# A change to a kernel

A Trainium2 kernel in raw Bass. Each change is traced through the code before it is run; then its result is given, and at the end why.

## The inputs

From the reference program:

~~~python
kernel_name = 'mk_xattn_ffn_d4_seqx_r8_7de162'
~~~

The reference program's inputs, by name, type and shape:

~~~text
x: float32 [16, 64, 256]
ctx_2048: float32 [16, 64, 256]
L0_xattn_w: float32 [256]
L0_xattn_u: float32 [256]
L0_ffn_W_gate: float32 [16, 256]
L0_ffn_W_qkv: float32 [768, 256]
L1_xattn_wq: float32 [256, 256]
L1_xattn_bq: float32 [256]
L1_xattn_wkv: float32 [512, 256]
L1_xattn_bkv: float32 [512]
L1_xattn_wp: float32 [256, 256]
L1_xattn_bp: float32 [256]
L1_ffn_input2: float32 [256, 256]
L1_ffn_scale: float32 []
L1_ffn_scale1: float32 []
L2_ffn_w_gate_up: float32 [2048, 256]
L2_ffn_w_proj: float32 [256, 1024]
L3_ffn_gate_w: float32 [8, 256]
L3_ffn_w1: float32 [8, 896, 256]
L3_ffn_w2: float32 [8, 256, 896]
L3_ffn_w3: float32 [8, 896, 256]
~~~

## The kernel

This version passes the check below. Parts that the changes do not touch are left out, as marked.

~~~python
from contextlib import ExitStack
import concourse.bass as bass
from concourse import mybir
F32 = mybir.dt.float32
BF16 = mybir.dt.bfloat16
I32 = mybir.dt.int32
U32 = mybir.dt.uint32
ALU = mybir.AluOpType
ACT = mybir.ActivationFunctionType
AX = mybir.AxisListType
P = 128
B, T, D = 16, 64, 256
N = B * T
NT = N // P
KC = D // P
H = 16
HD = D // H
HC = P // HD
NEG = -1e38
MASKED = -1e30
MAGIC = 1.5 * 2.0 ** 23
DH = 8
UNITS = N // DH
TU = P // DH
RING = 4
BEHIND = 13
F8_MAX = 448.0
ONES_BF16 = 0x3F803F80
F32_EPS = 2.0 ** -23
H6 = 4 * D
GROUP = 64
# ... lines 32 to 37 stand in the diff
        self.eng, self.sem, self.n = eng, sem, 0
    def link(self, ins):
        self.n = self.n + 1
        ins.then_inc(self.sem, 1)
        self.eng.wait_ge(self.sem, self.n)
def program(nc, x, ctx_2048, ctx_channels, L0_xattn_w, L0_xattn_u, L0_ffn_W_gate, L0_ffn_W_qkv, L1_xattn_wq, L1_xattn_bq,
            L1_xattn_wkv, L1_xattn_bkv, L1_xattn_wp, L1_xattn_bp, L1_ffn_input2, L1_ffn_scale, L1_ffn_scale1,
            L2_ffn_w_gate_up, L2_ffn_w_proj, L3_ffn_gate_w, L3_ffn_experts, out):
    with ExitStack() as ctx:
        def sb(name, shape, dt=F32):
            return ctx.enter_context(nc.sbuf_tensor(name, shape, dt))
        def sem(name):
            return ctx.enter_context(nc.semaphore(name))
        class Signals(dict):
            def __init__(self, stage):
                self.stage = stage
            def __missing__(self, name):
                self[name] = sem(self.stage + name)
                return self[name]
        X = sb("X", [P, NT * D])
        XN = sb("XN", [P, NT * D])
        ident = sb("ident", [P, P])
        identb = sb("identb", [P, P], BF16)
        stats = sb("stats", [P, NT * 6])
        meanvar = sb("meanvar", [P, NT * 2])
        vareps = sb("vareps", [P, NT])
        rstd = sb("rstd", [P, NT])
        half_neg = sb("half_neg", [P, NT])
        WORDS = 8 * 21 * 256
        region = sb("region", [P, WORDS])
        top = [WORDS]
        def carve(*shape, dt=F32, at=None):
# ... lines 70 to 72 left out
            words = n if dt in (F32, I32, U32) else (n + 1) // 2
# ... lines 74 to 76 left out
            assert at >= 0, "the shared region is full"
# ... lines 78 to 88 left out
        def ps(b, lo=0, hi=512):
            return bank[b // 2][:, 512 * (b % 2) + lo:512 * (b % 2) + hi]
# ... lines 91 to 108 left out
        s_xn = sem("norm_ready")
# ... lines 110 to 145 left out
        wide = sb("wide", [P, 22 * D])
# ... lines 147 to 163 left out
        q1 = XN[:, :].bitcast(BF16)
# ... lines 165 to 169 left out
        OALL = [wide[:, N * (2 + j):N * (3 + j)].rearrange("p (q d) -> p q d", d=D) for j in range(2)]
        NUM5 = [wide[:, 4 * N + D * j:4 * N + D * j + D] for j in range(2)]
        DEN5 = [wide[:, 4 * N + 2 * D + D * j:4 * N + 3 * D + D * j] for j in range(2)]
        low5 = top[0]
        n_dram = nc.dram_tensor("channel_maxima", (NT, 3 * TU * KC, P), BF16, kind="Internal").ap()
        o_dram = nc.dram_tensor("channel_values", (NT, 4, P, D), F32, kind="Internal").ap()
        c_dram = nc.dram_tensor("ctx_parts", (5, DH, UNITS, D), BF16, kind="Internal").ap()
        q_dram = nc.dram_tensor("norm_parts", (3, DH, UNITS, D), BF16, kind="Internal").ap()
# ... lines 178 to 184 left out
        def beside(n, dt=F32):
            words = n if dt == F32 else n // 2
            t_at[0] += words
            assert t_at[0] <= low5
# ... lines 189 to 194 left out
        traw = [wide[:, TCH * j:TCH * j + TCH] for j in range(2)]
# ... lines 196 to 203 left out
        H6B = [carve(H6) for _ in range(2)]
        HT6 = [carve(H6) for _ in range(2)]
        h6sq = carve(H6)
        ssq, sinv = carve(NT), carve(NT)
        s_tern = Signals("ternary_")
        top[0] = WORDS - 2 * NT * D
        C1 = carve(NT * D)
        PR7 = [carve(4, D) for _ in range(2)]
        VT7 = [carve(4, T) for _ in range(2)]
        nmax7, sum7 = carve(2, 4), carve(2, 4)
        s_batch = Signals("batch_")
        gwT = wide[:, 5 * P * KC * 4 - KC * E8:5 * P * KC * 4].rearrange("p (c e) -> p c e", c=KC)
        XT8 = wide[:, 0:KC * N].rearrange("p (c t) -> p c t", c=KC)
        at8 = [KC * N]
        def small(*shape, dt=F32):
            n = 1
            for q in shape:
                n *= q
            ap = wide[:, at8[0]:at8[0] + n]
            at8[0] += n
            if dt != F32:
                ap = ap.bitcast(dt)
            return ap.rearrange("p (a b) -> p a b", a=shape[0]) if len(shape) == 2 else ap
        route = {n: small(NT, E8) for n in ("lg", "ex", "pr", "m", "key", "o1", "o2", "p2", "cnt", "tot", "inc", "pos", "sel")}
        rc = {n: small(NT) for n in ("mx", "z", "rz", "m1", "m2", "k", "den", "n", "nt", "end", "base", "posf", "ones")}
        cnt_b = small(NT * E8 // 2).bitcast(BF16)
        before = small(P // 2).bitcast(BF16)
        onesb = small(P // 2).bitcast(BF16)
        before_f = small(P)
        reset = small(E8, NT)
        rev8 = small(E8)
        tile_no = small(SLOTS)
# ... lines 236 to 244 stand in the diff
        yb = [wide[:, 4 * D + D * j:5 * D + D * j] for j in range(2)]
        silu8 = wide[:, 6 * D:6 * D + I8]
# ... lines 247 to 254 stand in the diff
            e.bn_stats(stats[:, 6 * i:6 * i + 6], X[:, D * i:D * i + D])
        def vec_norm(e, ch, s, first=0):
            if s and s != 5:
                e.wait_ge(x_done, NT * s)
            if not s:
                e.wait_ge(s_loaded["x"], 16)
            for i in range(first, NT):
                if s == 5:
                    e.wait_ge(x_done, NT * (s - 1) + i + 1)
                last = e.bn_stats(stats[:, 6 * i:6 * i + 6], X[:, D * i:D * i + D])
            ch.link(last)
            for i in range(NT):
                last = e.bn_aggr(meanvar[:, 2 * i:2 * i + 2], stats[:, 6 * i:6 * i + 6])
            ch.link(last)
            e.tensor_scalar(vareps[:, :], meanvar[:, 1:2 * NT:2], 1e-5, None, ALU.add).then_inc(s_var, 1)
            e.wait_ge(s_rstd, s + 1)
            for i in range(NT):
                e.tensor_scalar(XN[:, D * i:D * i + D], X[:, D * i:D * i + D], meanvar[:, 2 * i:2 * i + 1],
                                rstd[:, i:i + 1], ALU.subtract, ALU.mult).then_inc(s_xn, 1)
        def pool_norm(e, s):
            e.wait_ge(s_var, s + 1)
            e.tensor_tensor(rstd[:, :], vareps[:, :], half_neg[:, :], ALU.pow).then_inc(s_rstd, 1)
        def quantise(e, ch, src, dst, sc):
            ch.link(e.tensor_reduce(sc[:, 0:1], src, AX.X, ALU.max, apply_absolute_value=True))
            ch.link(e.tensor_scalar(sc[:, 1:2], sc[:, 0:1], 1.0 / 127.0, 1e-8, ALU.mult, ALU.max))
            ch.link(e.reciprocal(sc[:, 2:3], sc[:, 1:2]))
            ch.link(e.tensor_scalar(dst, src, sc[:, 2:3], 127.0, ALU.mult, ALU.min))
            ch.link(e.tensor_scalar(dst, dst, -127.0, MAGIC, ALU.max, ALU.add))
            return e.tensor_scalar(dst, dst, MAGIC, sc[:, 1:2], ALU.subtract, ALU.mult)
        def round_f8(e, ch, v, m, out_):
            ch.link(e.tensor_scalar(m.bitcast(U32), v.bitcast(U32), 0x7F800000, None, ALU.bitwise_and))
            ch.link(e.tensor_scalar(m, m, 2.0 ** -6, 1.5 * 2.0 ** 20, ALU.max, ALU.mult))
            ch.link(e.tensor_tensor(v, v, m, ALU.add))
            ch.link(e.tensor_tensor(v, v, m, ALU.subtract))
            ch.link(e.tensor_scalar(m, v, F8_MAX, -F8_MAX, ALU.min, ALU.max))
            ch.link(e.tensor_tensor(m, v, m, ALU.subtract))
            ch.link(e.tensor_scalar(m, m, 3e38, 0.0, ALU.mult, ALU.mult))
            return e.tensor_tensor(out_, v, m, ALU.add)
        def split3(e, ch, src, rest, parts):
            ch.link(e.tensor_copy(parts[0], src))
            ch.link(e.tensor_tensor(rest, src, parts[0], ALU.subtract))
            ch.link(e.tensor_copy(parts[1], rest))
            ch.link(e.tensor_tensor(rest, rest, parts[1], ALU.subtract))
# ... lines 298 to 304 left out
        def pool_attention(e, ch, s):
            def kbd(i):
                if i >= 2:
                    e.wait_ge(s_att["scores_made"], NT * s + i - 1)
                for c in range(1 if s == 0 else KC):
                    src = kTs if s == 0 else KT[:, c, P * i:P * i + P]
                    last = e.tensor_tensor(KBD[i % 2][c], src.unsqueeze(1).broadcast_to([P, HC, P]),
                                           headmask.unsqueeze(2).broadcast_to([P, HC, P]), ALU.mult)
                last.then_inc(s_att["key_blocks"], 1)
            if s == 0:
                for t in range(NT + 1):
# ... lines 316 to 318 left out
                    if t < NT:
# ... lines 320 to 322 left out
                        e.tensor_copy(krep, SEL[:, t, 0:HD].unsqueeze(1).broadcast_to([P, HC, HD])).then_inc(s_att["key_repeated"], 1)
# ... lines 324 to 332 left out
        def pe_attention(e, s, token_to_channel):
# ... lines 334 to 344 left out
            if s == 0:
                token_to_channel(XN, 0, s_xn, NT)
            else:
# ... lines 348 to 361 left out
                token_to_channel(XN, 0, s_att["norm_quantised"], 0)
# ... lines 363 to 444 left out
            if s == 1:
                token_to_channel(XN, 0, s_att["out_quantised"], 0)
# ... lines 447 to 452 left out
        def act_attention(e, ch, s, leave, turned):
# ... lines 454 to 460 left out
            if s == 1:
                leave(QT, 4, s_att["q_in_psum"], s_att["q_ready"], bqcol, base=4)
# ... lines 463 to 516 left out
        def vec_attention(e, ch, s):
            vec_norm(e, ch, s + 1, (0, NT - 1)[s])
            if s == 1:
                e.wait_ge(s_xn, NT * (s + 2))
                amax, scale, inv = (gate[:, j, 0:NT] for j in range(3))
                ch.link(e.tensor_reduce(amax, XN[:, :].rearrange("p (t d) -> p t d", d=D), AX.X, ALU.max,
# ... lines 523 to 525 left out
                for i in range(NT):
                    xi = XN[:, D * i:D * i + D]
                    last = e.tensor_scalar(xi, xi, inv[:, i:i + 1], 127.0, ALU.mult, ALU.min)
                ch.link(last)
                ch.link(e.tensor_scalar(XN[:, :], XN[:, :], -127.0, MAGIC, ALU.max, ALU.add))
                for i in range(NT):
                    xi = XN[:, D * i:D * i + D]
                    e.tensor_scalar(xi, xi, MAGIC, scale[:, i:i + 1], ALU.subtract, ALU.mult)\
                        .then_inc(s_att["norm_quantised"], 1)
                vec_f8_weights(e, ch)
            def select(i):
# ... lines 537 to 544 left out
                e.tensor_reduce(nmx[:, 0:1], lg, AX.X, ALU.max, negate=True).then_inc(s_att["gates_read"], 1)
# ... lines 546 to 548 left out
                ch.link(e.tensor_reduce(gate[:, 5, 1:2], gate[:, 1, :], AX.X, ALU.max))
                ch.link(e.tensor_scalar(gate[:, 2, :], gate[:, 1, :], gate[:, 5, 1:2], None, ALU.is_equal))
                ind = gate[:, 2, :].unsqueeze(2).broadcast_to([P, H, HD])
# ... lines 552 to 558 left out
                ch.link(e.tensor_reduce(SEL[:, i, :].rearrange("p (s d) -> p s d", d=HD),
                                        tmp.rearrange("p (s h d) -> p s d h", h=H, d=HD), AX.X, ALU.add))
                e.tensor_scalar(SEL[:, i, HD:2 * HD], SEL[:, i, HD:2 * HD], gate[:, 5, 2:3], None, ALU.mult).then_inc(s_att["kv_selected"], 1)
            def shift(i):
# ... lines 563 to 566 left out
                ch.link(e.tensor_reduce(gate[:, 6, :], src, AX.X, ALU.max))
                if i >= 2:
                    e.wait_ge(s_att["probs_ready"], NT * s + i - 1)
                e.tensor_tensor(SS[i % 2].rearrange("p (h m) -> p h m", m=T), src,
                                gate[:, 6, :].unsqueeze(2).broadcast_to([P, H, T]), ALU.subtract).then_inc(s_att["scores_shifted"], 1)
# ... lines 572 to 576 left out
            def normalise(i):
                e.wait_ge(s_att["values_made"], NT * s + i + 1)
                o = ps(4 + i % 2, 0, H * (HD + 1)).rearrange("p (h d) -> p h d", d=HD + 1)
                ch.link(e.reciprocal(rec.unsqueeze(2), o[:, :, HD:HD + 1]))
                dst = OA[:, i, :]
                ins = e.tensor_tensor(dst.rearrange("p (h d) -> p h d", d=HD), o[:, :, 0:HD],
                                      rec.unsqueeze(2).broadcast_to([P, H, HD]), ALU.mult)
                ins.then_inc(s_att["out_normalised"], 1)
                e.wait_ge(s_att["out_normalised"], NT * s + i + 1)
                if s == 0:
                    xi = X[:, D * i:D * i + D]
# ... lines 588 to 590 left out
                else:
                    quantise(e, ch, dst, XN[:, D * i:D * i + D], gate[:, 7, 0:4]).then_inc(s_att["out_quantised"], 1)
# ... lines 593 to 599 left out
            if s == 1:
                for i in range(NT):
                    xi = X[:, D * i:D * i + D]
                    if i == 0:
                        for j in range(NT):
                            xj = X[:, D * j:D * j + D]
# ... lines 606 to 611 left out
        def vec_f8(e, ch):
            vec_norm(e, ch, 3, NT - 1)
            e.wait_ge(s_xn, 4 * NT)
            for hf in range(2):
                cols = slice(N * hf, N * hf + N)
                ch.link(e.tensor_scalar(f8a, XN[:, cols], fsc[:, 0:1], None, ALU.mult))
                ch.link(round_f8(e, ch, f8a, f8b, q1[:, cols]))
                e.wait_ge(s_dve, ch.n)
                e.sem_inc(s_f8["norm_rounded"], 1)
            for i in range(NT):
                e.wait_ge(s_f8["projected"], i + 2 - i % 2)
                xi = X[:, D * i:D * i + D]
# ... lines 624 to 679 left out
        def sp_stack_q(e, i):
            e.wait_ge(s_chan[f"norm_parts_stored{i % RING}"], 16 * 3 * (i // RING + 1))
            src = q_dram[:, :, TU * i:TU * i + TU, :].rearrange("j k u d -> (j k) (u d)")
            e.dma_start(QS[i % RING][0:ROWS, :, :].rearrange("p u d -> p (u d)"),
                        src.unsqueeze(0).broadcast_to([3, 3 * DH, TU * D])).then_inc(s_chan[f"stacked{i % RING}"], 16)
            e.dma_start(QS[i % RING][ROWS:ROWS + 3, :, :], fill5[0:3, :].rearrange("p (u d) -> p u d", d=D))\
                .then_inc(s_chan[f"stacked{i % RING}"], 16)
        def sp_channel(e):
            def store(i):
                if i < NT:
                    e.wait_ge(s_chan["norm_split"], i + 1)
                    sp_parts(e, i, q_dram, qpart, s_chan[f"norm_parts_stored{i % RING}"])
# ... lines 692 to 698 left out
            store(0)
            store(1)
            for i in range(RING):
                stack(i)
                store(i + 2)
            for i in range(NT + 2):
# ... lines 705 to 710 left out
                store(i + RING + 2)
# ... lines 712 to 726 left out
        def pool_context_parts(e, ch, h_):
# ... lines 728 to 731 left out
            e.sem_inc(s_chan["ctx_split"], 1)
        def pool_blank_keys(e, ch, i):
            if i == 0:
                e.wait_ge(s_chan["ctx_parts_stored"], 16 * 5 * NT)
            if i < RING:
                ch.link(e.memset(KS[i][64:P, :, :].rearrange("p u d -> p (u d)").bitcast(U32), 0))
            elif i == RING:
                ch.link(e.memset(fill5[0:32, :].bitcast(U32), 0))
            elif i == RING + 1:
                ch.link(e.memset(fill5[32:64, :].bitcast(U32), ONES_BF16))
                e.sem_inc(s_chan["fill_ready"], 1)
        def pool_channel(e, ch):
            e.wait_ge(x_done, 3 * NT)
            e.wait_ge(s_rstd, 4)
            for r in range(RING):
                ch.link(e.memset(QS[r][64:P, :, :].rearrange("p u d -> p (u d)").bitcast(U32), 0))
            e.sem_inc(s_chan["query_blanks"], 1)
            ch.link(e.memset(VT1[:, :, :, DH:2 * DH], 1.0))
            ch.link(e.memset(VT1[:, :, UNITS, 0:DH], 1.0))
            e.sem_inc(s_chan["value_columns"], 1)
# ... lines 752 to 853 left out
        def split_q(e, ch, i, rest):
            e.wait_ge(s_xn, 4 * NT + i + 1)
            cols = slice(D * i, D * i + D)
            split3(e, ch, XN[:, cols], rest, [q[:, cols] for q in qpart]).then_inc(s_chan["norm_split"], 1)
# ... lines 858 to 865 left out
        def add_values(e, ch, i):
            e.wait_ge(s_chan["sums_inverted"], i + 1)
            ch.link(e.tensor_tensor(NUM5[i % 2], NUM5[i % 2], DEN5[i % 2], ALU.mult))
            xi = X[:, D * i:D * i + D]
            e.tensor_tensor(xi, xi, NUM5[i % 2], ALU.add).then_inc(x_done, 1)
        def vec_channel(e, ch):
# ... lines 872 to 877 left out
            def maxima(w):
                i = w // TP5
                for u in range(2):
# ... lines 881 to 885 left out
                    e.tensor_reduce(nmax[i % 2][:, at_:at_ + KC], ps(u).rearrange("p (c n) -> p c n", c=KC), AX.X, ALU.max,
# ... lines 887 to 904 left out
        def later(w, n):
            return not isinstance(w, int) or w >= n
# ... lines 907 to 910 left out
        def spread(ap):
            return ap.unsqueeze(2).broadcast_to([P, TCH // GROUP, GROUP])
# ... lines 913 to 927 left out
        def vec_ternary_weights(e, ch, c):
# ... lines 929 to 935 left out
            ch.link(e.tensor_reduce(tscale[:, g], by_group(w), AX.X, ALU.add, apply_absolute_value=True))
# ... lines 937 to 940 left out
            e.tensor_tensor(by_group(tneg[c % 2]), by_group(w), spread(tlow[:, g]), ALU.is_lt).then_inc(s_tern["weights_signs"], 1)
        def pool_ternary_weights(e, ch, c):
# ... lines 943 to 945 left out
            ch.link(e.tensor_tensor(pos, pos, neg, ALU.subtract))
            ch.link(e.tensor_tensor(by_group(pos), by_group(pos), spread(tscb[:, g]), ALU.mult))
            ch.link(e.tensor_tensor(pos, pos, w, ALU.subtract))
# ... lines 949 to 956 left out
        def vec_ternary(e, ch):
# ... lines 958 to 978 left out
            def add(i):
                e.wait_ge(s_tern["projected"], i + 1)
                e.wait_ge(s_tern["rms_inverted"], i + 1)
                xi = X[:, D * i:D * i + D]
# ... lines 983 to 1025 left out
        def pe_ternary(e, token_to_channel):
# ... lines 1027 to 1035 left out
            token_to_channel(XN, 0, s_xn, 5 * NT)
# ... lines 1037 to 1069 left out
        def pe_batch(e):
            e.wait_ge(s_batch["ctx_masked"], 1)
            e.wait_ge(s_xn, 7 * NT)
            def scores(i):
                if i >= 2:
                    e.wait_ge(s_batch["probs_ready"], i - 1)
                for b in range(2):
                    for ec in range(KC):
                        last = e.matmul(bank[i % 2][:, 512 * b + D * ec:512 * b + D * ec + D],
                                        (C, C1)[b][:, D * i + P * ec:D * i + P * ec + P], XN[:, D * i:D * i + D],
# ... lines 1080 to 1101 left out
        def vec_batch(e, ch):
            vec_norm(e, ch, 6, NT - 1)
            def maxima(i):
                e.wait_ge(s_batch["scores_made"], i + 1)
                if i >= 2:
                    e.wait_ge(s_batch["probs_ready"], i - 1)
                ch.link(e.tensor_reduce(nmax7[:, i % 2, :], bank[i % 2][:, :].rearrange("p (j d) -> p j d", d=D), AX.X,
                                        ALU.max, negate=True))
                e.tensor_scalar(nmax7[:, i % 2, :], nmax7[:, i % 2, :], D ** -0.5, None, ALU.mult).then_inc(s_batch["maxima_ready"], 1)
            def weigh(i):
                e.wait_ge(s_batch["probs_ready"], i + 1)
                if i >= 2:
                    e.wait_ge(s_batch["values_made"], i - 1)
                ch.link(e.reciprocal(sum7[:, i % 2, :], sum7[:, i % 2, :]))
                for b in range(2):
                    for ec in range(KC):
                        j = 2 * b + ec
                        last = e.tensor_scalar(VT7[i % 2][:, j, :], CT[:, ec, P * i + T * b:P * i + T * b + T],
                                               sum7[:, i % 2, j:j + 1], None, ALU.mult)
                last.then_inc(s_batch["values_weighed"], 1)
            def add(i):
                e.wait_ge(s_batch["values_made"], i + 1)
                xi = X[:, D * i:D * i + D]
                e.tensor_tensor(xi, xi, ps(4 + i % 2, 0, D), ALU.add).then_inc(x_done, 1)
                if i >= 1:
                    tile_stats(e, 7, i - 1)
            for t in range(NT + 3):
                for fn, lag in ((weigh, 1), (maxima, 0), (add, 3)):
                    if 0 <= t - lag < NT:
                        fn(t - lag)
        def sp_experts(e):
            e.wait_ge(x_done, 6 * NT)
            e.dma_start(gwT, L3_ffn_gate_w).then_inc(s_moe["router_loaded"], 16)
            for x8 in range(E8):
# ... lines 1136 to 1153 stand in the diff
            last = first + (SLOTS - first) // 2 * 2
            def step(w, par, check):
                for fn, lag in fns:
                    if not check or 0 <= w - lag < SLOTS:
                        fn(w - lag, (par - lag) % 2)
            for w in range(first):
                step(w, w % 2, True)
            with e.Fori(first, last, 2) as w:
                step(w, 0, False)
                step(w + 1, 1, False)
            for w in range(last, SLOTS + most):
# ... lines 1165 to 1172 stand in the diff
            ch.link(e.tensor_copy(before, before_f))
            ch.link(e.memset(onesb, 1.0))
            ch.link(e.memset(reset, 1.0))
            ch.link(e.memset(reset[:, :, 0:1], 0.0))
# ... lines 1177 to 1196 stand in the diff
            wide_e = [P, NT, E8]
            def per_tile(a):
                return a.unsqueeze(2).broadcast_to(wide_e)
# ... lines 1200 to 1206 stand in the diff
            e.wait_ge(s_moe["logits_exp"], 1)
            ch.link(e.tensor_reduce(v["z"], r["ex"], AX.X, ALU.add))
            ch.link(e.reciprocal(v["rz"], v["z"]))
            ch.link(e.tensor_tensor(r["pr"], r["ex"], per_tile(v["rz"]), ALU.mult))
            for src, m, o in (("pr", "m1", "o1"), ("p2", "m2", "o2")):
                ch.link(e.tensor_reduce(v[m], r[src], AX.X, ALU.max))
                ch.link(e.tensor_tensor(r["m"], r[src], per_tile(v[m]), ALU.is_equal))
                ch.link(e.tensor_tensor(r["key"], r["m"], per_expert(rev8), ALU.mult))
                ch.link(e.tensor_reduce(v["k"], r["key"], AX.X, ALU.max))
                ch.link(e.tensor_tensor(r[o], r["key"], per_tile(v["k"]), ALU.is_equal))
                if o == "o1":
                    ch.link(e.scalar_tensor_tensor(r["p2"], r["o1"], -2.0, r["pr"], ALU.mult, ALU.add))
            e.tensor_tensor(cnt_b.rearrange("p (t e) -> p t e", e=E8), r["o1"], r["o2"], ALU.add).then_inc(s_moe["choices_made"], 1)
            ch.link(e.tensor_tensor(v["den"], v["m1"], v["m2"], ALU.add))
            ch.link(e.reciprocal(v["den"], v["den"]))
            e.tensor_tensor(weight8[:, 0, :], v["m1"], v["den"], ALU.mult)
            ch.link(e.tensor_tensor(weight8[:, 1, :], v["m2"], v["den"], ALU.mult))
            e.wait_ge(s_moe["ranks_made"], 1)
            ch.link(e.tensor_copy(r["tot"], ps(6, 64, 128).rearrange("p (t e) -> p e t", e=E8)))
            ch.link(e.tensor_tensor_scan(r["inc"].rearrange("p a b -> p (a b)"), reset.rearrange("p a b -> p (a b)"),
                                         r["tot"].rearrange("p a b -> p (a b)"), 0.0, ALU.mult, ALU.add))
            ch.link(e.tensor_tensor(r["cnt"], r["inc"], r["tot"], ALU.subtract))
            ch.link(e.tensor_scalar(v["nt"], r["inc"][:, :, NT - 1], 1.0 / P, (P - 1) / (2.0 * P), ALU.mult, ALU.add))
            ch.link(e.tensor_scalar(v["nt"], v["nt"], MAGIC, None, ALU.add))
            ch.link(e.tensor_scalar(v["nt"], v["nt"], MAGIC, None, ALU.subtract))
            ch.link(e.tensor_tensor_scan(v["end"], v["ones"], v["nt"], 0.0, ALU.mult, ALU.add))
            ch.link(e.tensor_tensor(v["base"], v["end"], v["nt"], ALU.subtract))
            ch.link(e.tensor_scalar(v["base"], v["base"], float(P), None, ALU.mult))
            ch.link(e.tensor_tensor(r["pos"], ps(6, 0, 64).rearrange("p (t e) -> p t e", e=E8),
                                    r["cnt"].rearrange("p e t -> p t e"), ALU.add))
# ... lines 1237 to 1250 stand in the diff
                for hf in range(2):
                    cols = slice(I8 // 2 * hf, I8 // 2 * (hf + 1))
                    e.wait_ge(s_moe["silu_ready"], 2 * s + hf + 1)
                    e.tensor_tensor(HB8[par][:, cols], silu8[:, cols], bank[hf][:, 512:512 + I8 // 2], ALU.mult)\
                        .then_inc(s_moe["hidden_ready"], 1)
            def hidden_T(s, par):
                e.wait_ge(s_moe["hidden_turned"], s + 1)
                if later(s, 2):
                    e.wait_ge(s_moe["down_made"], s - 1)
                e.tensor_copy(HT8[par][:, 512:I8], bank[2][:, 512:I8]).then_inc(s_moe["hidden_T_vector"], 1)
            def result(s, par):
                e.wait_ge(s_moe["down_made"], s + 1)
                if later(s, 2):
                    e.wait_ge(s_moe[f"results_stored{par}"], 8 * (s - par))
# ... lines 1265 to 1271 stand in the diff
        def act_experts(e, turned):
# ... lines 1273 to 1279 stand in the diff
                    e.wait_ge(s_moe["gate_up_made"], 2 * s - 2)
                e.activation(xbT[par], ps(6, 0, D), ACT.Copy).then_inc(s_moe["rows_T_ready"], 1)
            def gate_silu(s, par):
                for hf in range(2):
                    e.wait_ge(s_moe["gate_up_made"], 2 * s + hf + 1)
                    if later(s, 1):
                        e.wait_ge(s_moe["hidden_ready"], 2 * s + hf - 1)
                    e.activation(silu8[:, I8 // 2 * hf:I8 // 2 * (hf + 1)], bank[hf][:, 0:I8 // 2], ACT.Silu)\
                        .then_inc(s_moe["silu_ready"], 1)
            def hidden_T(s, par):
                e.wait_ge(s_moe["hidden_turned"], s + 1)
                if later(s, 2):
# ... lines 1292 to 1297 stand in the diff
            e.wait_ge(s_moe["router_loaded"], 16)
            for i in range(NT):
                for c in range(KC):
                    last = e.matmul(ps(5, E8 * i, E8 * i + E8), XT8[:, c, P * i:P * i + P], gwT[:, c, :], start=(c == 0),
                                    stop=(c == KC - 1))
            last.then_inc(s_moe["logits_in_psum"], 1)
# ... lines 1304 to 1309 stand in the diff
                e.wait_ge(s_moe[f"rows_in{par}"], 8 * (s - par) + 16)
                if later(s, 1):
                    e.wait_ge(s_moe["rows_T_ready"], s)
                for c in range(KC):
                    last = e.transpose(ps(6, P * c, P * c + P), xb[par][:, P * c:P * c + P], ident[:, :])
                last.then_inc(s_moe["rows_turned"], 1)
            def expert(s):
                return e.value_load(etab[0:1, bass.ds(s, 1)], min_val=0, max_val=(E8 - 1) * ESIZE)
            def gate_up(s, par):
                off = expert(s)
                e.wait_ge(s_moe["rows_T_ready"], s + 1)
                hw = I8 // 2
                for hf in range(2):
                    if later(s, 1):
                        e.wait_ge(s_moe["hidden_ready"], 2 * s + hf - 1)
                    for c in range(KC):
                        for gu in range(2):
                            last = e.matmul(bank[hf][:, 512 * gu:512 * gu + hw], xbT[par][:, P * c:P * c + P],
                                            region[:, bass.ds(off + (2 * gu + c) * I8 + hw * hf, hw)],
                                            start=(c == 0), stop=(c == KC - 1))
                    last.then_inc(s_moe["gate_up_made"], 1)
            def hidden_T(s, par):
                e.wait_ge(s_moe["hidden_ready"], 2 * s + 2)
                if later(s, 1):
                    e.wait_ge(s_moe["hidden_T_scalar"], s)
                    e.wait_ge(s_moe["hidden_T_vector"], s)
                for k in range(I8 // P):
                    last = e.transpose(bank[2][:, P * k:P * k + P], HB8[par][:, P * k:P * k + P], ident[:, :])
                last.then_inc(s_moe["hidden_turned"], 1)
            def down(s, par):
                off = expert(s)
                e.wait_ge(s_moe["hidden_T_scalar"], s + 1)
                e.wait_ge(s_moe["hidden_T_vector"], s + 1)
                if later(s, 1):
                    e.wait_ge(s_moe["results_ready"], s)
                for k in range(I8 // P):
                    last = e.matmul(ps(7, 0, D), HT8[par][:, P * k:P * k + P],
                                    region[:, bass.ds(off + 4 * I8 + D * k, D)], start=(k == 0), stop=(k == I8 // P - 1))
                last.then_inc(s_moe["down_made"], 1)
            slot_steps(e, [(rows_T, 0), (down, 3), (hidden_T, 2), (gate_up, 1)])
        block = ctx.enter_context(nc.Block())
        @block.sync
        def _(e):
            e.dma_start(X[:, :].rearrange("p (t d) -> p t d", d=D),
                        x.rearrange("(t b) s d -> (b s) t d", b=2)).then_inc(s_loaded["x"], 16)
            for dst, src in ((ucol, L0_xattn_u), (wcol, L0_xattn_w), (bqcol, L1_xattn_bq), (bkcol, L1_xattn_bkv[0:D])):
                e.dma_start(dst, src.rearrange("(c p) -> p c", p=P), allow_slow_non_contiguous=True).then_inc(s_loaded["cols"], 16)
            for dst, src in ((bvrow, L1_xattn_bkv[D:2 * D]), (bprow, L1_xattn_bp)):
                e.dma_start(dst, src.partition_broadcast(P)).then_inc(s_loaded["cols"], 16)
            e.dma_start(wq_raw, L1_xattn_wq.rearrange("(r p) d -> p r d", p=P)).then_inc(s_loaded["wqp"], 16)
            e.dma_start(wp_raw, L1_xattn_wp.rearrange("(r p) d -> p r d", p=P)).then_inc(s_loaded["wqp"], 16)
            e.dma_start(C.rearrange("p (t d) -> p t d", d=D),
                        ctx_2048.rearrange("(t b) s d -> (b s) t d", b=2)).then_inc(s_loaded["ctx"], 16)
            e.dma_start(CT, ctx_channels).then_inc(s_loaded["ctxT"], 16)
            e.dma_start(wqkvT, L0_ffn_W_qkv).then_inc(s_loaded["wqkv"], 16)
            e.dma_start(wgT, L0_ffn_W_gate).then_inc(s_loaded["wqkv"], 16)
            e.dma_start(wkvT, L1_xattn_wkv).then_inc(s_loaded["wkv"], 16)
            for i in range(NT // 2):
                sp_context_parts(e, i)
            e.wait_ge(x_done, NT)
            e.dma_start(q2_raw, L1_ffn_input2.rearrange("(c p) d -> p c d", p=P)).then_inc(s_f8["weights_loaded"], 16)
            e.dma_start(fsc[:, 0:1], L1_ffn_scale.unsqueeze(0).partition_broadcast(P)).then_inc(s_f8["weights_loaded"], 16)
            e.dma_start(fsc[:, 1:2], L1_ffn_scale1.unsqueeze(0).partition_broadcast(P)).then_inc(s_f8["weights_loaded"], 16)
            for i in range(NT // 2, NT):
                sp_context_parts(e, i)
# ... lines 1375 to 1380 stand in the diff
                e.dma_start(out_tiles[i], X[:, D * i:D * i + D]).then_inc(s_out, 16)
            e.wait_ge(s_out, 16 * NT)
        @block.gpsimd
        def _(e):
            ch = Chain(e, s_pool)
            e.memset(half_neg[:, :], -0.5)
            ch.link(e.memset(ident[:, :], 0.0))
            ch.link(e.affine_select(out=ident[:, :], in_=ident[:, :], compare_op=ALU.not_equal, fill=1.0, base=0,
                                    pattern=[[-1, P]], channel_multiplier=1))
            e.tensor_copy(identb[:, :], ident[:, :]).then_inc(s_ident, 1)
            e.wait_ge(s_loaded["cols"], 96)
            ch.link(e.tensor_scalar(nucol, ucol, -1.0, None, ALU.mult))
            ch.link(e.tensor_scalar(nwcol, wcol, -1.0, None, ALU.mult))
            for c in range(KC):
                ch.link(e.tensor_copy(DEC[c][:, 0:N], wcol[:, c:c + 1].broadcast_to([P, N])))
                e.memset(DEC[c][:, 0:N:T], NEG).then_inc(s_dec, 1)
            pool_norm(e, 0)
            pool_context_parts(e, ch, 0)
            e.wait_ge(s_loaded["ctxT"], 16)
            for c in range(KC):
                e.wait_ge(s_e1, c + 1)
                ch.link(e.tensor_tensor(EV[c][:, 0:N], E[c][:, 0:N], CT[:, c, :], ALU.mult))
                e.wait_ge(s_scan, c + 1)
                ch.link(e.tensor_tensor(DEN[c][:, 0:N], A[c][:, 0:N], QS_[c][:, 0:N], ALU.mult))
                e.tensor_tensor(DEN[c][:, 0:N], DEN[c][:, 0:N], E[c][:, 0:N], ALU.add).then_inc(s_den, 1)
            e.wait_ge(x_done, 1 * NT)
            ch.link(e.memset(headmask, 1.0))
            ch.link(e.affine_select(out=headmask, in_=headmask, compare_op=ALU.is_ge, fill=0.0, base=0,
                                    pattern=[[-HD, HC]], channel_multiplier=1))
            ch.link(e.affine_select(out=headmask, in_=headmask, compare_op=ALU.is_ge, fill=0.0, base=HD - 1,
                                    pattern=[[HD, HC]], channel_multiplier=-1))
            ch.link(e.iota(revh, [[-1, H]], base=H, channel_multiplier=0, allow_small_or_imprecise_dtypes=True))
            ch.link(e.memset(causal_f, 0.0))
            for b in range(2):
                ch.link(e.affine_select(out=causal_f[T * b:T * b + T, :], in_=causal_f[T * b:T * b + T, :],
                                        compare_op=ALU.is_ge, fill=MASKED, base=0, pattern=[[-1, T]],
                                        channel_multiplier=1))
            ch.link(e.tensor_copy(causal, causal_f.unsqueeze(1).broadcast_to([P, HC, T])))
# ... lines 1419 to 1437 left out
        def _(e):
            e.wait_ge(s_ident, 1)
            def token_to_channel(src, first, ready, base):
                for g in range(2 * KC):
                    c, hf = g % KC, g // KC
                    e.wait_ge(ready, base + 4 * (hf + 1))
# ... lines 1444 to 1448 left out
            token_to_channel(XN, 4, s_xn, 0)
# ... lines 1450 to 1476 left out
        def _(e):
            ch = Chain(e, s_act)
            def turned(dst, first, what):
                leave(dst, first, s_turn, s_turned, base=TURN[what])
            def leave(dst, first, full, done, bias=None, base=0):
                for g in range(2 * KC):
                    c, hf = g % KC, g // KC
                    e.wait_ge(full, base + g + 1)
# ... lines 1485 to 1511 left out
        def _(e):
# ... lines 1513 to 1525 left out
            for c in range(KC):
                ch.link(e.tensor_tensor_scan(O[c][:, 1:N + 1], DEC[c][:, 0:N], XT[:, c, :], NEG, ALU.add, ALU.max))
                ch.link(e.tensor_tensor(G[c][:, 0:N], XT[:, c, :], O[c][:, 0:N], ALU.subtract))
# ... lines 1529 to 1541 left out
            Xv = X[:, :].rearrange("p (t d) -> p t d", d=D)
# ... lines 1543 to 1561 left out
def kernel(**inputs):
# ... lines 1563 to 1571 left out
    inputs["L3_ffn_experts"] = _np.concatenate(
        [_channel_rows(_np.asarray(inputs[n])).reshape(E8, P, -1) for n in ("L3_ffn_w1", "L3_ffn_w3", "L3_ffn_w2")], axis=2)
    arrays, args = {}, []
    for name in _INS:
        a = _np.ascontiguousarray(inputs[name])
        arrays[f"in_{name}_dram"] = a
        args.append(nc.dram_tensor(f"in_{name}_dram", a.shape, _mybir.dt.from_np(a.dtype), kind="ExternalInput").ap())
    args.append(nc.dram_tensor("out_0_dram", (B, T, D), _mybir.dt.float32, kind="ExternalOutput").ap())
# ... lines 1580 to 1582 left out
~~~

## The check

Each version is built for the chip and then run in the instruction-level simulator with its race detector on. The run must end, and the outputs must be finite and agree with the reference within bounds. A version can fail by a data race, a semaphore race, a deadlock, NaN or inf, wrong values, a read of memory that it has not written, or a refusal by the build. The simulator fills memory that was never written with NaN and refuses most reads of bytes that still belong to an earlier tile.

## Change 1, to the kernel above

~~~diff
--- before.py
+++ after.py
@@ -32,6 +32,7 @@
 E8, I8 = 8, 896
 ESIZE = 3 * I8 * D // P
 SLOTS = (2 * N + E8 * (P - 1)) // P
+ROWS8 = 2 * N + SLOTS * P
 STAGES = 8
 class Chain:
     def __init__(self, eng, sem):
@@ -236,9 +237,7 @@
         cmp8 = small(SLOTS, E8)
         etf = small(SLOTS)
         assert at8[0] <= 20 * D - KC * E8
-        zero8 = wide[:, 20 * D:21 * D]
         weight8 = sb("weight8", [P, 2, NT])
-        pos8 = sb("pos8", [P, 2, NT], U32)
         etab = sb("etab", [P, SLOTS], I32)
         xb = [wide[:, D * j:D * j + D] for j in range(2)]
         xbT = [wide[:, 2 * D + D * j:3 * D + D * j] for j in range(2)]
@@ -247,8 +246,19 @@
         HB8 = [wide[:, 6 * D + I8 * (j + 1):6 * D + I8 * (j + 2)] for j in range(2)]
         HT8 = [XN[:, I8 * j:I8 * j + I8] for j in range(2)]
         YG = region[:, 0:2 * NT * D].rearrange("p (k t d) -> p k t d", k=2, t=NT)
-        xs_dram = nc.dram_tensor("slot_rows", (SLOTS * P, D), F32, kind="Internal").ap()
-        ys_dram = nc.dram_tensor("slot_results", (SLOTS * P, D), F32, kind="Internal").ap()
+        lo_hot = wide[:, 0:NT * P].bitcast(BF16).rearrange("p (j l) -> p j l", l=P)
+        hi_hot = small(2 * NT * 2 * SLOTS // 2).bitcast(BF16).rearrange("p (j v s) -> p j v s", v=2, s=SLOTS)
+        lane_no, slot_no, tile_base = small(P), small(SLOTS), small(2 * NT)
+        slot_of, lane_of, posk = small(2, NT), small(2, NT), small(2, NT)
+        lane_1 = small(1)
+        spare_row = small(SLOTS)
+        source = small(SLOTS)
+        spare = small(SLOTS)
+        assert at8[0] <= 20 * D - KC * E8
+        to_row = sb("to_row", [P, SLOTS], U32)
+        from_row = sb("from_row", [P, SLOTS], U32)
+        xn_dram = nc.dram_tensor("norm_rows", (N, D), F32, kind="Internal").ap()
+        ys_dram = nc.dram_tensor("choice_results", (ROWS8, D), F32, kind="Internal").ap()
         s_moe = Signals("moe_")
         def tile_stats(e, s, i):
             e.wait_ge(x_done, NT * (s - 1) + i + 1)
@@ -1136,18 +1146,13 @@
                 if x8 == E8 - 2:
                     e.wait_ge(x_done, 7 * NT)
                 e.dma_start(region[:, ESIZE * x8:ESIZE * x8 + ESIZE], L3_ffn_experts[x8]).then_inc(s_moe["experts_loaded"], 16)
-            e.wait_ge(s_moe["constants"], 1)
-            e.dma_start(xs_dram.rearrange("(s p) d -> p s d", p=P), zero8.unsqueeze(1).broadcast_to([P, SLOTS, D]))\
-                .then_inc(s_moe["zeros_stored"], 16)
-            e.wait_ge(s_moe["rows_scattered"], 16 * 2 * NT)
-            def load(s, par):
-                if later(s, 2):
-                    e.wait_ge(s_moe["rows_turned"], s - 1)
-                e.dma_start(xb[par], xs_dram[bass.ds(s * P, P), :]).then_inc(s_moe[f"rows_in{par}"], 16)
-            def store(s, par):
-                e.wait_ge(s_moe["results_ready"], s + 1)
-                e.dma_start(ys_dram[bass.ds(s * P, P), :], yb[par]).then_inc(s_moe[f"results_stored{par}"], 16)
-            slot_steps(e, [(load, 0), (store, 4)])
+        def results_in(e, j):
+            e.wait_ge(s_moe["results_stored0"], 16 * ((SLOTS + 1) // 2))
+            e.wait_ge(s_moe["results_stored1"], 16 * (SLOTS // 2))
+            for k in range(2):
+                e.dma_start(YG[:, k, 2 * j:2 * j + 2, :],
+                            ys_dram[N * k + 2 * P * j:N * k + 2 * P * (j + 1), :].rearrange("(t p) d -> p t d", p=P))\
+                    .then_inc(s_moe[f"results_in{j}"], 16)
         def slot_steps(e, fns):
             most = 4
             first = most + 2 + most % 2
@@ -1165,8 +1170,6 @@
                 step(w, w % 2, True)
         def pool_experts(e, ch):
             pool_norm(e, 6)
-            ch.link(e.memset(zero8, 0.0))
-            e.sem_inc(s_moe["constants"], 1)
             ch.link(e.memset(before_f, 1.0))
             ch.link(e.affine_select(out=before_f, in_=before_f, compare_op=ALU.is_ge, fill=0.0, base=-1,
                                     pattern=[[1, P]], channel_multiplier=-1))
@@ -1177,20 +1180,29 @@
             ch.link(e.memset(rc["ones"], 1.0))
             ch.link(e.iota(rev8, [[-1, E8]], base=E8, channel_multiplier=0, allow_small_or_imprecise_dtypes=True))
             ch.link(e.iota(tile_no, [[1, SLOTS]], base=0, channel_multiplier=0, allow_small_or_imprecise_dtypes=True))
+            ch.link(e.iota(lane_no, [[1, P]], base=0, channel_multiplier=0, allow_small_or_imprecise_dtypes=True))
+            ch.link(e.iota(slot_no, [[1, SLOTS]], base=0, channel_multiplier=0, allow_small_or_imprecise_dtypes=True))
+            ch.link(e.iota(tile_base, [[P, 2 * NT]], base=0, channel_multiplier=0, allow_small_or_imprecise_dtypes=True))
+            ch.link(e.iota(lane_1, [[0, 1]], base=1, channel_multiplier=1, allow_small_or_imprecise_dtypes=True))
+            ch.link(e.iota(spare_row, [[P, SLOTS]], base=2 * N + 1, channel_multiplier=1, allow_small_or_imprecise_dtypes=True))
             e.sem_inc(s_moe["constants"], 1)
             pool_norm(e, 7)
-            e.wait_ge(s_moe["zeros_stored"], 16)
-            for k in range(2):
-                e.wait_ge(s_moe["slots_known"], k + 1)
-                for i in range(NT):
-                    e.indirect_dma_start(xs_dram, bass.IndirectOffsetOnAxis(ap=pos8[:, k, i:i + 1], axis=0),
-                                         XN[:, D * i:D * i + D], None).then_inc(s_moe["rows_scattered"], 16)
-            e.wait_ge(s_moe["results_stored0"], 16 * ((SLOTS + 1) // 2))
-            e.wait_ge(s_moe["results_stored1"], 16 * (SLOTS // 2))
-            for i in range(NT):
-                for k in range(2):
-                    e.indirect_dma_start(YG[:, k, i, :], None, ys_dram,
-                                         bass.IndirectOffsetOnAxis(ap=pos8[:, k, i:i + 1], axis=0)).then_inc(s_moe[f"results_gathered{i}"], 16)
+            e.wait_ge(s_moe["rows_known"], 1)
+            e.wait_ge(s_moe["norm_stored"], 16)
+            def load(s):
+                if s >= 2:
+                    e.wait_ge(s_moe["rows_turned"], s - 1)
+                e.indirect_dma_start(xb[s % 2], None, xn_dram,
+                                     bass.IndirectOffsetOnAxis(ap=from_row[:, s:s + 1], axis=0)).then_inc(s_moe[f"rows_in{s % 2}"], 16)
+            def store(s):
+                e.wait_ge(s_moe["results_ready"], s + 1)
+                e.indirect_dma_start(ys_dram, bass.IndirectOffsetOnAxis(ap=to_row[:, s:s + 1], axis=0),
+                                     yb[s % 2], None).then_inc(s_moe[f"results_stored{s % 2}"], 16)
+            for w in range(SLOTS + 4):
+                if w < SLOTS:
+                    load(w)
+                if w >= 4:
+                    store(w - 4)
         def vec_experts(e, ch):
             vec_norm(e, ch, 7, NT - 1)
             r, v = route, rc
@@ -1200,7 +1212,7 @@
             def per_expert(a):
                 return a.unsqueeze(1).broadcast_to(wide_e)
             e.wait_ge(s_moe["logits_in_psum"], 1)
-            e.wait_ge(s_moe["constants"], 2)
+            e.wait_ge(s_moe["constants"], 1)
             ch.link(e.tensor_copy(r["lg"], ps(5, 0, NT * E8).rearrange("p (t e) -> p t e", e=E8)))
             ch.link(e.tensor_reduce(v["mx"], r["lg"], AX.X, ALU.max))
             e.tensor_tensor(r["lg"], r["lg"], per_tile(v["mx"]), ALU.subtract).then_inc(s_moe["logits_shifted"], 1)
@@ -1237,14 +1249,31 @@
             ch.link(e.tensor_tensor(r["pos"], r["pos"], per_expert(v["base"]), ALU.add))
             for k, o in enumerate(("o1", "o2")):
                 ch.link(e.tensor_tensor(r["sel"], r["pos"], r[o], ALU.mult))
-                ch.link(e.tensor_reduce(v["posf"], r["sel"], AX.X, ALU.add))
-                ch.link(e.tensor_copy(pos8[:, k, :], v["posf"]))
-                e.sem_inc(s_moe["slots_known"], 1)
+                ch.link(e.tensor_reduce(posk[:, k, :], r["sel"], AX.X, ALU.add))
+            ch.link(e.tensor_scalar(slot_of, posk, 1.0 / P, -(P - 1) / (2.0 * P), ALU.mult, ALU.add))
+            ch.link(e.tensor_scalar(slot_of, slot_of, MAGIC, None, ALU.add))
+            ch.link(e.tensor_scalar(slot_of, slot_of, MAGIC, None, ALU.subtract))
+            ch.link(e.scalar_tensor_tensor(lane_of, slot_of, -float(P), posk, ALU.mult, ALU.add))
+            ch.link(e.tensor_tensor(hi_hot[:, :, 0, :], slot_no.unsqueeze(1).broadcast_to([P, 2 * NT, SLOTS]),
+                                    slot_of.rearrange("p k t -> p (k t)").unsqueeze(2).broadcast_to([P, 2 * NT, SLOTS]), ALU.is_equal))
+            ch.link(e.tensor_tensor(hi_hot[:, :, 1, :], hi_hot[:, :, 0, :],
+                                    tile_base.unsqueeze(2).broadcast_to([P, 2 * NT, SLOTS]), ALU.mult))
+            ch.link(e.tensor_scalar(hi_hot[:, :, 0, :], hi_hot[:, :, 0, :], lane_1, None, ALU.mult))
+            for k in range(2):
+                e.tensor_tensor(lo_hot[:, NT * k:NT * k + NT, :], lane_no.unsqueeze(1).broadcast_to([P, NT, P]),
+                                lane_of[:, k, :].unsqueeze(2).broadcast_to([P, NT, P]), ALU.is_equal).then_inc(s_moe["rows_marked"], 1)
             ch.link(e.tensor_tensor(cmp8, tile_no.unsqueeze(2).broadcast_to([P, SLOTS, E8]),
                                     v["end"].unsqueeze(1).broadcast_to([P, SLOTS, E8]), ALU.is_ge))
             ch.link(e.tensor_reduce(etf, cmp8, AX.X, ALU.add))
             ch.link(e.tensor_scalar(etf, etf, E8 - 1.0, float(ESIZE), ALU.min, ALU.mult))
             e.tensor_copy(etab[:, :], etf).then_inc(s_moe["tile_experts"], 1)
+            e.wait_ge(s_moe["rows_summed"], 1)
+            ch.link(e.tensor_copy(spare, ps(3, SLOTS, 2 * SLOTS)))
+            ch.link(e.scalar_tensor_tensor(source, ps(3, 0, SLOTS), -1.0, spare, ALU.add, ALU.add))
+            ch.link(e.scalar_tensor_tensor(spare, source, 0.0, spare_row, ALU.is_lt, ALU.mult))
+            ch.link(e.tensor_tensor(source, source, spare, ALU.add))
+            ch.link(e.tensor_copy(to_row[:, :], source))
+            e.tensor_scalar(from_row[:, :], to_row[:, :], N - 1, None, ALU.bitwise_and).then_inc(s_moe["rows_known"], 1)
             def hidden(s, par):
                 if later(s, 2):
                     e.wait_ge(s_moe["hidden_turned"], s - 1)
@@ -1265,7 +1294,7 @@
                 e.tensor_copy(yb[par], ps(7, 0, D)).then_inc(s_moe["results_ready"], 1)
             slot_steps(e, [(hidden_T, 2), (result, 3), (hidden, 1)])
             for i in range(NT):
-                e.wait_ge(s_moe[f"results_gathered{i}"], 32)
+                e.wait_ge(s_moe[f"results_in{i // 2}"], 32)
                 xi = X[:, D * i:D * i + D]
                 ch.link(e.scalar_tensor_tensor(xi, YG[:, 0, i, :], weight8[:, 0, i:i + 1], xi, ALU.mult, ALU.add))
                 e.scalar_tensor_tensor(xi, YG[:, 1, i, :], weight8[:, 1, i:i + 1], xi, ALU.mult, ALU.add).then_inc(x_done, 1)
@@ -1273,7 +1302,11 @@
             turned(XT8, 0, "moe")
             e.wait_ge(s_moe["logits_shifted"], 1)
             e.activation(route["ex"], route["lg"], ACT.Exp).then_inc(s_moe["logits_exp"], 1)
+            e.wait_ge(s_xn, 8 * NT)
+            e.dma_start(xn_dram.rearrange("(t p) d -> p t d", p=P), XN[:, :].rearrange("p (t d) -> p t d", d=D))\
+                .then_inc(s_moe["norm_stored"], 16)
             e.wait_ge(s_moe["tile_experts"], 1)
+            e.wait_ge(s_moe["rows_known"], 1)
             def rows_T(s, par):
                 e.wait_ge(s_moe["rows_turned"], s + 1)
                 if later(s, 2):
@@ -1292,6 +1325,8 @@
                     e.wait_ge(s_moe["down_made"], s - 1)
                 e.activation(HT8[par][:, 0:512], bank[2][:, 0:512], ACT.Copy).then_inc(s_moe["hidden_T_scalar"], 1)
             slot_steps(e, [(rows_T, 0), (hidden_T, 2), (gate_silu, 1)])
+            for j in (1, 3):
+                results_in(e, j)
         def pe_experts(e, token_to_channel):
             token_to_channel(XN, 0, s_xn, 7 * NT)
             e.wait_ge(s_turned, TURN["moe"] + 4)
@@ -1304,6 +1339,11 @@
             e.wait_ge(s_moe["choices_made"], 1)
             e.matmul(ps(6, 0, 64), before, cnt_b, start=True, stop=True)
             e.matmul(ps(6, 64, 128), onesb, cnt_b, start=True, stop=True).then_inc(s_moe["ranks_made"], 1)
+            for j in range(2 * NT):
+                e.wait_ge(s_moe["rows_marked"], 1 + j // NT)
+                last = e.matmul(ps(3, 0, 2 * SLOTS), lo_hot[:, j, :], hi_hot[:, j, :, :].rearrange("p v s -> p (v s)"),
+                                start=(j == 0), stop=(j == 2 * NT - 1))
+            last.then_inc(s_moe["rows_summed"], 1)
             e.wait_ge(s_moe["tile_experts"], 1)
             e.wait_ge(s_moe["experts_loaded"], 16 * E8)
             def rows_T(s, par):
@@ -1375,6 +1415,8 @@
             sp_first_keys(e)
             sp_channel(e)
             sp_experts(e)
+            for j in (0, 2):
+                results_in(e, j)
             out_tiles = out.rearrange("(t b) s d -> t (b s) d", b=2)
             for i in range(NT):
                 e.wait_ge(x_done, NT * (STAGES - 1) + i + 1)
~~~

### Trace

1. The hunks in order.
 - Constants: `ROWS8 = 2 * N + SLOTS * P`. SLOTS = 3064 // 128 = 23, so ROWS8 = 2048 + 2944 = 4992.
 - Buffers: `zero8`, `pos8` and `xs_dram` go. `lo_hot`, `hi_hot`, the index tables, `to_row`, `from_row` and `xn_dram` come, and `ys_dram` is resized.
 - SP: the zero store, slot loads and slot stores go. `results_in` reads `ys_dram` into YG.
 - Pool: five iotas are added. Scatter and final gather become a gather per slot and a scatter per slot.
 - Vector: `constants` is waited at 1. Slot and lane marks and a PSUM read of bank 3 are added.
 - Vector tail: it waits on `results_in{i // 2}`.
 - Act: it stores XN to `xn_dram`, waits on `rows_known`, and runs `results_in` 1 and 3.
 - PE: 16 matmuls go into `ps(3, 0, 46)`.
 - SP tail: it runs `results_in` 0 and 2.

2. Space in `wide`. `small` starts at 2048. Thirteen route tables (832) reach 2880, thirteen of `rc` (104) reach 2984, `cnt_b` 3016, `before` 3080, `onesb` 3144, `before_f` 3272, `reset` 3336, `rev8` 3344, `tile_no` 3367, `cmp8` 3551, `etf` 3574. Then `hi_hot` takes 368 to 3942, `lane_no` reaches 4070, `slot_no` 4093, `tile_base` 4109, three 16-word tables 4157, `lane_1` 4158, `spare_row` 4181, `source` 4204, `spare` 4227. The assert allows 5104.

3. SBUF total, per partition: X and XN 16384, region 172032, wide 22528, ident and identb 768, stats to half_neg 352, weight8 64, etab 92, the two new tables 184. That is 212404 bytes against about 212992 usable. Other `sb` calls may stand in left-out lines, so the total cannot be closed; the growth is 184 − 64 = 120 bytes. Semaphore names fall in number.

4. Do the wider constants hit live data in `wide` while the batch stage runs? Pool writes them after `pool_norm(e, 6)`, which needs `s_var` 7, hence every x_done of the ternary stage. Long-lived data cannot sit there, because OALL, NUM5 and DEN5 covered 2048 to 5120 in the channel stage. The batch buffers printed (C1, PR7, VT7) are carved from `region`. No conflict is printed.

5. The index arithmetic. `posk` = 128·slot + lane. `slot_of` takes posk/128 − 127/256, which lies within ±0.497 of the slot, and MAGIC rounds it to the slot. Lane 0 of slot 5 gives 4.504, rounding to 5; lane 127 gives 5.496, also 5. `lane_of` = posk − 128·slot.

6. The sums. `hi_hot[:, :, 1, :]` is made from plane 0 before plane 0 is scaled by `lane_1`, and both are linked. Plane 0 holds p + 1 ≤ 128 and plane 1 holds 128·j ≤ 1920 = 15·128, all exact in bf16. Each (lane, slot) is claimed at most once, so `source` = p + 1 − 1 + 128j, with j = 8k + t; that is N·k + 128t + p. An empty place gives −1, then −1 + 2049 + p + 128s, at most 4991 < 4992. `from_row` masks with 1023, giving 128t + p or a finite spare row. `results_in` reads `N * k + 2 * P * j` with (t p), the same order. All 2048 read rows are written; spare rows are never read.

7. Operand legality. `tensor_copy(spare, ps(3, SLOTS, 2 * SLOTS))` followed by one PSUM input in `scalar_tensor_tensor` keeps to the Trainium skill's PSUM page, which permits one PSUM tensor input per Vector instruction. The new Pool operands are SBUF or DRAM. The matmul output is 46 fp32 columns in one bank, with `start` only at j = 0. The bitwise operation is U32 to U32.

8. Is `lo_hot` over XT8 safe? It covers `wide` 0 to 1024. Vector waits on `logits_in_psum`, the increment on PE's last XT8 matmul, before any mark. PE waits `rows_marked` 1 for j = 0..7 and 2 for j = 8..15; `hi_hot` was linked before either increment. xb occupies 0 to 512 and is written by Pool after `rows_known`, which follows Vector's wait on `rows_summed`. xbT is written later still. HB8[1], 3328 to 4224, overlaps `hi_hot` and `source`, but Vector writes it only after the linked reads and `rows_summed`.

9. Bank 3 is `bank[1][:, 512:1024]`. Its former batch readers finished before PE saw all of the eighth norm through `token_to_channel(XN, 0, s_xn, 7 * NT)` and `s_turned`. The next writer is `gate_up`, behind `rows_T_ready`, `rows_turned`, `rows_in` and finally `rows_known`, which follows Vector's reads. `ps(6)` transposes sit behind the same chain.

10. XN to DRAM. Act waits `s_xn` 64, all eight norms, and increments `norm_stored` by 16; Pool waits 16 before its first gather. HT8 overwrites XN from Act and Vector only after `hidden_turned`, which descends from a Pool gather, hence from `norm_stored`. Can HT8 overtake the DMA's read of XN? The full 16 closes that: the DMA page counts it as all data landed.

11. Pool's loop by hand. w = 0, 1: free loads. w = 2 waits `rows_turned` 1, w = 3 waits 2. w = 4 waits `rows_turned` 3, loads slot 4, then store(0) waits `results_ready` 1. PE step 3 turns slot 3 (loaded at w = 3) and runs down(0), so result(0) arrives. w = 5: load(5) needs slot 3 turned, then store(1). result(2) needs `results_stored0` 16, from store(0). PE step 5 needs load(5), already past store(0). Middle, w = 12: load waits 11, store(8) waits 9. Last: w = 22 loads slot 22, and w = 26 stores slot 22. No cycle appears.

12. Semaphore ambiguity. Load(2) is issued after `rows_turned` 1, so after PE passed `rows_in0` ≥ 16; load(4) after it passed 32. Store(2) waits `results_ready` 3, issued after Vector passed `results_stored0` ≥ 16. Different in-flight DMAs cannot meet one wait.

13. Startup waits. Vector blocks on `rows_summed`; PE reaches it after `ranks_made`, needing only marks. Act's `norm_stored` comes after `logits_exp` and needs only XN. The removed first `constants` increment matches the wait lowered from 2 to 1.

14. Tail. Even slots number 12 and odd 11: `16 * ((SLOTS + 1) // 2)` = 192 and `16 * (SLOTS // 2)` = 176, exact totals. All stores done implies all `down` matmuls done, so YG may overwrite expert weights. Each `results_in{j}` gets two DMAs, 32, and covers tiles 2j and 2j + 1; SP and Act together cover j = 0..3. Act reaches its pair after its slot loop and blocks nobody.

15. In-flight scatters into `ys_dram` hit distinct rows, since real rows and spare rows are unique across slots; the removed scatters into `xs_dram` were likewise unordered in a kernel that passes.

16. The riskiest new access is HT8 overwriting XN and xb overwriting `lo_hot`; `e.wait_ge(s_moe["norm_stored"], 16)` and `e.wait_ge(s_moe["rows_known"], 1)` close them. The residual doubt is the tight SBUF total. The forecast is that the version passes.

Verdict before the run: it passes the check (chance of passing: 84 in 100).

### Result

The version passed the check. It also gave the right result on a Trainium2 chip.

## Why change 1 passed

A near version failed with a data race:

~~~text
RaceCondition: Single-core race (core 0)
WRITE(choice_results) without proper synchronization with prior op WRITE(choice_results) that updates moe_results_stored1 to 144, but this WRITE only waited on moe_results_stored1 >= 128. Both are SDMA packets (numbered per (queue, engine) ring, over the whole run, in the order their producers registered them): prior is packet #39 on SWDGE queue 0 (qPoolDynamic) engine 10; current is packet #41 on SWDGE queue 0 (qPoolDynamic) engine 10: same ring (engine 10), but no packet from #39 up to (not including) #41 carries DMB or WB, and a bit on the later packet itself orders nothing before it. Remed [cut]
[cut]
~~~

From that version to this one:

~~~diff
--- before.py
+++ after.py
@@ -33,5 +33,5 @@
 ESIZE = 3 * I8 * D // P
 SLOTS = (2 * N + E8 * (P - 1)) // P
-ROWS8 = 2 * N + P
+ROWS8 = 2 * N + SLOTS * P
 STAGES = 8
 class Chain:
@@ -251,5 +251,6 @@
         lane_no, slot_no, tile_base = small(P), small(SLOTS), small(2 * NT)
         slot_of, lane_of, posk = small(2, NT), small(2, NT), small(2, NT)
-        lane_1, lane_spare = small(1), small(1)
+        lane_1 = small(1)
+        spare_row = small(SLOTS)
         source = small(SLOTS)
         spare = small(SLOTS)
@@ -1184,5 +1185,5 @@
             ch.link(e.iota(tile_base, [[P, 2 * NT]], base=0, channel_multiplier=0, allow_small_or_imprecise_dtypes=True))
             ch.link(e.iota(lane_1, [[0, 1]], base=1, channel_multiplier=1, allow_small_or_imprecise_dtypes=True))
-            ch.link(e.iota(lane_spare, [[0, 1]], base=2 * N + 1, channel_multiplier=1, allow_small_or_imprecise_dtypes=True))
+            ch.link(e.iota(spare_row, [[P, SLOTS]], base=2 * N + 1, channel_multiplier=1, allow_small_or_imprecise_dtypes=True))
             e.sem_inc(s_moe["constants"], 1)
             pool_norm(e, 7)
@@ -1270,5 +1271,5 @@
             ch.link(e.tensor_copy(spare, ps(3, SLOTS, 2 * SLOTS)))
             ch.link(e.scalar_tensor_tensor(source, ps(3, 0, SLOTS), -1.0, spare, ALU.add, ALU.add))
-            ch.link(e.tensor_scalar(spare, source, 0.0, lane_spare, ALU.is_lt, ALU.mult))
+            ch.link(e.scalar_tensor_tensor(spare, source, 0.0, spare_row, ALU.is_lt, ALU.mult))
             ch.link(e.tensor_tensor(source, source, spare, ALU.add))
             ch.link(e.tensor_copy(to_row[:, :], source))
~~~

The easiest place to break is Pool's `store(s)`, which scatters a whole slot to `ys_dram`, empty places included. The next store need not wait for the last to land. The order comes through Vector's `result`, which waits on `results_stored{par}` for the slot two earlier of its own parity.

Store 18 follows result 18, which waited for `results_stored0` at 144, and result 17, which waited for `results_stored1` at 8·16 = 128. Nothing before store 18 waits for store 17, whose increment makes 144. The message shows 128 against 144, so the pair is slots 17 and 18.

In the near version an empty place got `lane_spare`, 2N + p, the same row in every slot; two adjacent slots with an empty lane p then write one row. Here `spare_row` adds 128·s, so the row is 2048 + 128s + p, at most 4991 under `ROWS8` = 4992. Filled places map to distinct rows below 2048, so no two stores share a row and no order is needed.

The deciding rule is the message's: two unordered writes to the same DRAM rows are a race, on one ring too. The DMA page agrees that two DMAs through one engine are unordered. The spare rows are never read; the near version on a chip: not run.

The trace in hindsight. The forecast was right. Step 15 decided it, with the row formula of step 6: "real rows and spare rows are unique across slots".

Step 6 is false in "128t + p or a finite spare row": `from_row` masks with 1023, so an empty place gathers an ordinary row of `xn_dram`, which has 1024 rows. Row 4991 becomes 895.

Step 16 misplaces the risk in calling HT8 over XN and xb over `lo_hot` the riskiest accesses; the near run failed on the `choice_results` scatters that step 15 had closed.

The other numbers recount correctly. Step 3 could not total the SBUF, and step 4 rested partly on left-out users of `wide`; the pass settles both for this build and run.

To carry over. When scatters by row index may be in flight together, compute the row of every padding lane for two adjacent scatters: a shared dump row is a write race even if nobody reads it.
